# A change to a kernel

A Trainium2 kernel in raw Bass. Each change is traced through the code before it is run; then its result is given, and at the end why.

## The inputs

The reference program's inputs, by name, type and shape:

~~~text
x: float32 [4096, 256]
adj: float32 [4096, 4096]
L0_gnn_weight: float32 [256, 256]
L0_gnn_bias: float32 [256]
L0_ffn_Wg: float32 [256, 8]
L0_ffn_bg: float32 [8]
L0_ffn_W1: float32 [8, 256, 256]
L0_ffn_b1: float32 [8, 256]
L0_ffn_W2: float32 [8, 256, 256]
L0_ffn_b2: float32 [8, 256]
L1_gnn_W: float32 [256, 256]
L1_gnn_b: float32 [256]
L1_ffn_router_w: float32 [256, 8]
L1_ffn_Wg: float32 [8, 256, 512]
L1_ffn_Wu: float32 [8, 256, 512]
L1_ffn_Wd: float32 [8, 512, 256]
L1_ffn_Sg: float32 [256, 512]
L1_ffn_Su: float32 [256, 512]
L1_ffn_Sd: float32 [512, 256]
~~~

## The kernel

This version passes the check below. Parts that the changes do not touch are left out, as marked.

~~~python
from contextlib import ExitStack
import concourse.bass as bass
from concourse import mybir
F32 = mybir.dt.float32
F16 = mybir.dt.float16
I32 = mybir.dt.int32
ALU = mybir.AluOpType
ACT = mybir.ActivationFunctionType
AX = mybir.AxisListType.X
P = 128
N = 4096
D = 256
E = 8
TOPK = 2
KD = D // P
NB = N // P
GB = 4
NG = NB // GB
BK = 2
NQ = NB // BK
RING = 4
GR = GB * P
SW = 2 * D + 2
TR = 2 * P
TILES = TOPK * N // TR + E
NSH = N // TR
# ... lines 27 to 33 stand in the diff
B0 = 2 * (KD * H0 + H0 // P * D)
EW0 = B0 + H0 + D
EW1 = 2 * (2 * KD * H1 + H1 // P * D)
LN_S = 2.0 ** 11
W_S = 2.0 ** 8
S_S = 2.0 ** 8
A_S = 2.0 ** 8
H_S = 2.0 ** 6
# ... lines 42 to 45 left out
class Count:
    def __init__(self, eng, sem, base):
        self.eng, self.sem, self.base, self.n = eng, sem, base, 0
    def inc(self, ins):
        ins.then_inc(self.sem, 1)
        self.n += 1
# ... lines 52 to 59 stand in the diff
        def sb(name, shape, dt):
            return ctx.enter_context(nc.sbuf_tensor(name, shape, dt))
        def sem(name):
            return ctx.enter_context(nc.semaphore(name))
        ps = ctx.enter_context(nc.psum_tensor("ps", [P, 8, 512], F32))
        TB, MB = 4, 6
# ... lines 66 to 68 left out
        xres = sb("xres", [P, NB, D], F32)
        wshared = sb("wshared", [P, EW1], F16)
# ... lines 71 to 73 left out
        before = sb("before", [P, P], F16)
# ... lines 75 to 85 left out
        adjh = arena[:, W_SREG + W_AF:W_G].bitcast(F16).rearrange("p (s v k r) -> p s v k r", s=RING, v=2, k=BK)
        w0 = arena[:, W_G:W_G + E * EW0 // 2].bitcast(F16)
# ... lines 88 to 97 stand in the diff
        o += 1024
# ... lines 99 to 105 stand in the diff
        stt = sb("stt", [P, GB, 6], F32)
        mv = sb("mv", [P, GB, 2], F32)
        ve = sb("ve", [P, GB], F32)
        rstd = sb("rstd", [P, GB], F32)
        deg = sb("deg", [P, NB], F32)
        sscale = sb("sscale", [P, NB], F32)
# ... lines 112 to 118 stand in the diff
        rk = sb("rk", [P, GB, E], F32)
        run = sb("run", [P, E], F32)
        rank = sb("rank", [P, 2, GB], F32)
        xif = sb("xif", [P, 2, GB], F32)
        xidx = sb("xidx", [P, 2, GB], I32)
# ... lines 124 to 137 left out
        tsel = sb("tsel", [P, TILES], F32)
        rowi = sb("rowi", [P, TILES], I32)
# ... lines 140 to 149 stand in the diff
        stage_hi, stage_lo = sem("stage_hi"), sem("stage_lo")
        adj_in = [sem(f"adj_in{i}") for i in range(RING)]
        adj_hi, adj_lo, adj_used = sem("adj_hi"), sem("adj_lo"), sem("adj_used")
        acc_done, acc_read = sem("acc_done"), sem("acc_read")
        dv, yi_taken, carrier = sem("dve_steps"), sem("result_rows_taken"), sem("carrier")
        ve_ready, rstd_ready = sem("ve_ready"), sem("rstd_ready")
        t_ready, xhi, xlo = sem("t_ready"), sem("xhi"), sem("xlo")
        biased = sem("biased")
        tp_done, xT_done = sem("tp_done"), sem("xT_done")
        mm_done, s_hi, s_lo = sem("mm_done"), sem("s_hi"), sem("s_lo")
        mask_ready, rank_done = sem("mask_ready"), sem("rank_done")
        idx_ready, scat, rows_free = sem("idx_ready"), sem("scattered"), sem("rows_free")
        pool_set, pool_cst, x2_mid, deg_pow = sem("pool_set"), sem("pool_cst"), sem("x2_mid"), sem("deg_pow")
        xs_out = sem("xs_out")
        tables, diff_ready, exp_ready, wt_ready = sem("tables"), sem("diff_ready"), sem("exp_ready"), sem("wt_ready")
        deg_ready, dis_ready = sem("deg_ready"), sem("dis_ready")
        padded = sem("padded")
        xg_in = [sem(f"xg_in{i}") for i in range(RING)]
        turned, xT_ready = sem("turned"), sem("xT_ready")
        g_done, u_done, down_done = sem("g_done"), sem("u_done"), sem("down_done")
# ... lines 170 to 176 stand in the diff
            if not isinstance(v, int) or v > 0:
                eng.wait_ge(s, v)
        def settled(eng):
            eng.sem_inc(carrier, 1)
# ... lines 181 to 198 left out
        STATIC = FIRST + SECOND
        BIAS_AT = len(STATIC)
        BIASES = [(1 + i % 2, a["b1"] if i < 2 else a["b2"], i % 2) for i in range(4)]
        NSTAT = len(STATIC) + 4
        EXP0 = NSTAT
        EXP1 = EXP0 + E
# ... lines 205 to 209 left out
        def sview(slot, k, h):
            return stage[:, slot, 0:k * h].rearrange("p (k h) -> p k h", k=k)
# ... lines 212 to 277 left out
        def _(sp):
# ... lines 279 to 310 left out
            for q in range(2, RING):
# ... lines 312 to 326 stand in the diff
                    v1, v2 = a["W1"][e:e + 1], a["W2"][e:e + 1]
                else:
                    v1, v2 = a["W1"][bass.ds(e, 1)], a["W2"][bass.ds(e, 1)]
                for m, v in enumerate((v1, v2)):
                    sp.dma_start(stage[:, 0, m * 512:(m + 1) * 512].rearrange("p (k h) -> p k h", k=KD),
                                 v.rearrange("o (k p) h -> p (o k) h", p=P)).then_inc(stage_in[0], 16)
            def graph(L):
                if L == 1:
                    for q in range(RING):
                        load_adj(L, 0, q)
                    for s in range(RING):
                        sp.wait_ge(y_out[s], 32 * TILES // RING)
                    load_results(0, 0, 0)
                    sp.wait_ge(yg_in[0], 16)
# ... lines 341 to 346 left out
                if L == 0:
                    for n in range(len(FIRST), len(FIRST) + 3):
# ... lines 349 to 358 stand in the diff
                        if q == 6 and L == 0:
                            load_expert0(g - 1)
                        if q == 11 and L == 1:
                            store_shared_rows(g - 1)
# ... lines 363 to 371 stand in the diff
                sp.wait_ge(xlo, g + (NG * 3 + 1))
                sp.dma_start(xs[bass.ds(g * GR, GR), :].rearrange("(b p) c -> p b c", p=P), rows[:, 0, :, 0:2 * D]).then_inc(xs_out, 16)
# ... lines 374 to 423 stand in the diff
                with sp.Fori(r0 + 1, r0 + TILES // RING) as r:
                    load_tiles(L, False, r)
# ... lines 426 to 429 left out
            def store_out(j):
                dst = out[bass.ds(j * GR, GR), :].rearrange("(b p) d -> p b d", p=P)
                src = xres[:, bass.ds(j * GB, GB), :]
                sp.wait_ge(yg_used, j + (NG + 1))
# ... lines 434 to 446 left out
        def _(act):
# ... lines 448 to 479 left out
            def support_round(L, jj, h):
                j = 2 * jj + h
                c = j + 2 * NG * L
                first = isinstance(j, int) and j == 0
                if not first:
                    support_adj(L, jj, 2 * h)
                copy_xT(c, 0)
                copy_xT(c, 1)
                support_hi(L, j, 0)
                copy_xT(c, 2)
                support_hi(L, j, 1)
                copy_xT(c, 3)
                if not (isinstance(j, int) and j == NG - 1):
                    norm_hi(c + 1, 1 - h)
                support_hi(L, j, 2)
                if not first:
                    support_adj(L, jj, 2 * h + 1)
                support_hi(L, j, 3)
# ... lines 498 to 502 left out
            def graph(L):
# ... lines 504 to 523 left out
                def group(g, q, static):
# ... lines 525 to 528 left out
                    if q == 9:
# ... lines 530 to 535 stand in the diff
                            split_static(act, n, "hi") if n < NSTAT else split_expert0(act, 0, "hi")
# ... lines 537 to 539 left out
                with act.Fori(2 - L, NG) as g:
                    for q in range(NQ):
# ... lines 542 to 552 stand in the diff
                    need(act, g_done, T - 1)
                else:
                    need(act, u_done, 2 * T - 2 * (TILES + 1))
                nc.scalar.copy(xTe[:, p, :], psTe[p]).then_inc(xT_ready, 1)
            def unit_hidden(L, n, p):
                act.wait_ge(g_done, n + 1)
                if L == 0:
                    need(act, hl_ready, n - 1)
                    nc.scalar.activation(hf[:, p, :], ps[:, p, :], ACT.Gelu,
                                         scale=1 / (LN_S * W_S)).then_inc(h_ready, 1)
# ... lines 563 to 569 left out
            def experts(L):
                T0, rounds = TILES * L, (TILES + NSH * L) // RING
                nu = 1 + L
                def round_of(r, e=None, nxt=True):
                    for u in range(RING):
                        T = 4 * r + u
                        for q in range(nu):
                            if q == 0 and (nxt or u < RING - 1):
                                tile_xT(L, T + 1, (u + 1) % 2)
                            unit_hidden(L, unit(L, T, q), (u * nu + q) % 2)
# ... lines 580 to 589 stand in the diff
                        round_of(r + r0, 2 * r)
                    r0 += NSH // RING - 1
# ... lines 592 to 599 left out
        def _(pe):
# ... lines 601 to 646 left out
            def support_round(L, jj, h):
                j = 2 * jj + h
                c = j + 2 * NG * L
                def k_before(i):
                    if not (isinstance(j, int) and j == 0):
                        k_block(L, j - 1, 1 - h, i)
                turn(c, 0, h)
                turn(c, 1, h)
                k_before(0)
                support_mm(L, c, j, 0)
                turn(c, 2, h)
                support_mm(L, c, j, 1)
                k_before(1)
                turn(c, 3, h)
                support_mm(L, c, j, 2)
                k_before(2)
                support_mm(L, c, j, 3)
                k_before(3)
# ... lines 665 to 681 left out
            def graph(L):
# ... lines 683 to 692 left out
                with pe.Fori(1, NG) as g:
                    for q in range(NQ):
# ... lines 695 to 704 left out
                        for kk in range(BK):
                            b = q * BK + kk
                            mm = graph_k(L, q % RING, kk, b, b == 0, b == NB - 1,
# ... lines 708 to 713 stand in the diff
                route_scores(L, NG - 1, 2)
                route_ranks(L, NG - 1)
            def tile_turn(T, r, u):
                pe.wait_ge(xg_in[u], 16 * r + 16)
                need(pe, xT_ready, T - 1)
                for v in range(2 * KD):
                    for b in range(2):
                        mm = pe.transpose(psTe[u % 2][:, v * TR + b * P:v * TR + (b + 1) * P],
                                          xg[:, u, b, v * P:(v + 1) * P], ident[:, :])
                mm.then_inc(turned, 1)
# ... lines 724 to 745 left out
            def unit_up(L, T, tp, q, up_, w, off):
                n = unit(L, T, q)
                if q == 0:
                    pe.wait_ge(xT_ready, T + 1)
                if L == 0:
                    need(pe, h_ready, n - 1)
                    hidden(up_, tp, w, off, H0, q, off + B0).then_inc(g_done, 1)
                else:
                    need(pe, sg_ready, n - (TILES + 1))
                    hidden(up_, tp, w, off, H1, q, None).then_inc(g_done, 1)
                    need(pe, h_ready, n - 1)
                    hidden(2 + up_, tp, w, off + c1, H1, q, None).then_inc(u_done, 1)
# ... lines 758 to 781 left out
            def experts(L):
                base = TILES * L
                last = base + TILES + (NSH if L else 0)
# ... lines 785 to 798 stand in the diff
                                unit_down(L, T - 1, (u - 1) % 2, nu - 1, (i - 1) % 2, *of[u])
                def routed(r, rr, nxt=True):
                    regs = experts_of(L, rr)
                    round_of(r, [(w, c) for c in regs], True, nxt)
# ... lines 803 to 817 stand in the diff
                    pe.wait_ge(tables, 2)
                    pe.wait_ge(stage_lo, EXP1 + 3 * E)
                    regs = experts_of(1, 0, 1)
# ... lines 821 to 823 left out
                regs = routed(last // RING - 1, TILES // RING - 1, False)
# ... lines 825 to 828 left out
            experts(1)
# ... lines 830 to 838 stand in the diff
                return ap.rearrange("p (n o) -> p n o", o=1).to_broadcast(shape)
            def adj_lo_of(L, n, s):
                dve.wait_ge(adj_hi, n + 1)
                v.scalar_tensor_tensor(adjh[:, s, 1], adjf[:, s], A_S, adjh[:, s, 0], ALU.mult,
                                       ALU.subtract).then_inc(adj_lo, 1)
            def norm_stats(st, blk, c):
                settled(dve)
                for i in range(GB):
                    ins = v.bn_stats(stt[:, i, :], xres[:, bass.ds(blk + i, 1), :])
# ... lines 848 to 855 left out
            def norm_rows(st, blk, c):
                dve.wait_ge(rstd_ready, c + 1)
                need(dve, xlo, c)
                for i in range(GB):
                    ins = v.tensor_scalar(tn[:, i, :], xres[:, bass.ds(blk + i, 1), :].rearrange("p o d -> p (o d)"),
                                          mv[:, i, 0:1], rstd[:, i:i + 1], ALU.subtract, ALU.mult)
                ins.then_inc(t_ready, 1)
            def norm_lo(c, slot):
                dve.wait_ge(xhi, c + 1)
                v.scalar_tensor_tensor(rows[:, slot, :, D:2 * D], tn[:, :, :], LN_S, rows[:, slot, :, 0:D], ALU.mult,
                                       ALU.subtract).then_inc(xlo, 1)
            def support_lo(L, j, i):
                b = GB * j + i
                dve.wait_ge(s_hi, NB * L + GB * j + (i + 1))
                v.scalar_tensor_tensor(Sx[:, bass.ds(b, 1), D + 2:2 * D + 2], ps[:, MB + i % 2:MB + i % 2 + 1, 0:D],
                                       sscale[:, bass.ds(b, 1)], Sx[:, bass.ds(b, 1), 0:D], ALU.mult,
# ... lines 872 to 889 stand in the diff
                j = 2 * jj + h
                c = j + 2 * NG * L
                first = isinstance(j, int) and j == 0
                more = not (isinstance(j, int) and j == NG - 1)
                if not first:
# ... lines 895 to 901 stand in the diff
                    norm_rows(None, GB * (j + 1), c + 1)
                support_lo(L, j, 1)
                if more:
                    norm_lo(c + 1, 1 - h)
                support_lo(L, j, 2)
                if not first:
                    adj_lo_of(L, 2 * j + (L * NBUN + 1), 2 * h + 1)
                support_lo(L, j, 3)
            def route_read(L, g):
# ... lines 911 to 918 left out
                dve.wait_ge(acc_read, GB * g + (NB * L + GB))
            def route_choose(L, g, st):
                dve.wait_ge(mm_done, GB * (g + (2 * L + 1) * NG) + GB)
                shp = [P, GB, E]
# ... lines 923 to 926 left out
                else:
                    st.inc(v.tensor_scalar(lg[:, :, :], raw, sc, None, ALU.mult))
# ... lines 929 to 937 stand in the diff
                    st.wait()
                    st.inc(v.tensor_reduce(rr[:, c, :], eqt[:, :, :], AX, ALU.max))
                    st.wait()
                    st.inc(v.tensor_tensor(oh[:, c, gs, :], bc(desc[:, :], shp, 1), bc(rr[:, c, :], shp, 2),
                                           ALU.is_equal))
                    st.wait()
                    if c == 0:
# ... lines 945 to 950 stand in the diff
                shp = [P, GB, E]
                st.inc(v.tensor_tensor(rk[:, :, :], psR[:, 0:GB * E].rearrange("p (b e) -> p b e", b=GB),
                                       bc(run[:, :], shp, 1), ALU.add))
                st.wait()
                st.inc(v.tensor_tensor(run[:, :], psR[:, GB * E:(GB + 1) * E], run[:, :], ALU.add))
                for c in range(TOPK):
                    st.inc(v.tensor_tensor(eqt[:, :, :], rk[:, :, :], oh[:, c, gs, :], ALU.mult))
                    st.wait()
                    st.inc(v.tensor_reduce(rank[:, c, :], eqt[:, :, :], AX, ALU.add))
                    st.wait()
# ... lines 961 to 965 left out
            def route(L, g, part):
                c = g + (2 * L + 1) * NG
                b0 = AT[L]["route"] + LR * g
# ... lines 969 to 975 left out
                elif part == 3:
# ... lines 977 to 986 stand in the diff
                    st.inc(ins)
                    st.wait()
# ... lines 989 to 1006 left out
                do(v.tensor_scalar(woff[:, :, 1:RING + 1], of_round, float(E - 1), float(ew), ALU.min, ALU.mult))
# ... lines 1008 to 1025 stand in the diff
                    adj_lo_of(L, L * NBUN, 0)
                    adj_lo_of(L, L * NBUN + 1, 1)
# ... lines 1028 to 1035 stand in the diff
                    for n in range(len(FIRST)):
                        split_static(dve, n, "lo")
# ... lines 1038 to 1047 left out
                with dve.Fori(1, NG // 2 - 1) as jj:
                    support_round(L, jj, 0)
                    support_round(L, jj, 1)
                support_round(L, NG // 2 - 1, 0)
# ... lines 1052 to 1058 stand in the diff
                        split_expert0(dve, g - 1, "lo")
                    adj_lo_of(L, layer_bundle(L, g, q), q % RING)
# ... lines 1061 to 1066 left out
                with dve.Fori(2 - L, NG) as g:
                    for q in range(NQ):
# ... lines 1069 to 1077 stand in the diff
                need(dve, hl_ready, n - 1)
                v.scalar_tensor_tensor(hf[:, p, :], ps[:, 2 + p, :], 1 / (LN_S * W_S), sg[:, p, :], ALU.mult,
                                       ALU.mult).then_inc(h_ready, 1)
            def unit_lo(n, p):
                dve.wait_ge(hh_ready, n + 1)
                v.scalar_tensor_tensor(hs[:, p, 1, :], hf[:, p, :], H_S, hs[:, p, 0, :], ALU.mult,
                                       ALU.subtract).then_inc(hl_ready, 1)
# ... lines 1085 to 1091 stand in the diff
                if rr is None:
                    x_b = xres[:, bass.ds(2 * T - 2 * TILES, 2), :]
# ... lines 1094 to 1100 stand in the diff
                nu = 1 + L
                ahead = NSH // RING if L else 0
                def round_of(r, shared, prev, e=None):
                    for u in range(RING):
                        T = 4 * r + u
                        for q in range(nu):
                            i = nu * u + q
                            n = unit(L, T, q)
                            if L:
                                unit_mul(n, i % 2)
                            if q == 0 and not shared:
                                result_rows(T, r - ahead, u)
                            unit_lo(n, i % 2)
                            if q == 0:
                                before_ = prev if u == 0 else "shared" if shared else "routed"
                                if before_ == "shared":
                                    tile_y(L, T - 1, (u - 1) % RING)
                                elif before_ == "routed":
                                    tile_y(L, T - 1, (u - 1) % RING, r - ahead - (1 if u == 0 else 0))
                            if e is not None and i % 4 < 3:
# ... lines 1121 to 1126 stand in the diff
                round_of(r0, False, "shared" if L else None)
                with dve.Fori(r0 + 1, rend) as r:
                    round_of(r, False, "routed")
                tile_y(L, RING * rend - 1, RING - 1, rend - 1 - ahead)
            dve.wait_ge(pool_cst, 1)
            v.memset(zeros[:, :], 0.0).then_inc(cst, 1)
            v.memset(sscale[:, :], S_S / (LN_S * W_S))
            v.memset(escale[:, :], 1 / (S_S * A_S))
            v.memset(mk[:, :, :], 0.0)
            v.memset(run[:, :], 0.0)
            v.memset(Sx[:, :, D:D + 2], 1.0)
# ... lines 1138 to 1141 left out
            v.tensor_copy(ltf[:, :, :], lti[:, :, :]).then_inc(cst, 1)
            dve.wait_ge(cst, 2)
            v.tensor_scalar(ltf[:, :, :], ltf[:, :, :], 0.0, None, ALU.is_gt).then_inc(cst, 1)
            dve.wait_ge(cst, 3)
            graph(0)
            experts(0)
            graph(1)
# ... lines 1149 to 1158 stand in the diff
            pool.sem_inc(rows_free, 1)
            g_.memset(ident[:, :], 0.0)
# ... lines 1161 to 1164 left out
            g_.memset(neghalf[:, :], -0.5).then_inc(pool_set, 1)
# ... lines 1166 to 1170 left out
            g_.iota(desci[:, :], [[-1, E]], base=E, channel_multiplier=0)
# ... lines 1172 to 1178 stand in the diff
                g_.tensor_tensor(rstd[:, :], ve[:, :], neghalf[:, 0:GB], ALU.pow).then_inc(rstd_ready, 1)
            def add_bias(L, j):
                pool.wait_ge(t_ready, j + 2 * NG * L + 1)
                x4 = xres[:, bass.ds(GB * j, GB), :]
                g_.tensor_tensor(x4, x4, bias[L][:, :].rearrange("p (o d) -> p o d", o=1).to_broadcast([P, GB, D]),
                                 ALU.add).then_inc(biased, 1)
            def scatters(L, g):
# ... lines 1186 to 1210 stand in the diff
                    scatters(L, g)
                if L == 0:
                    pool.wait_ge(deg_ready, 1)
                    g_.tensor_tensor(deg[:, :], deg[:, :], neghalf[:, 0:NB], ALU.pow).then_inc(deg_pow, 1)
            def scatter_result(L, t, u):
# ... lines 1216 to 1222 stand in the diff
                t0 = (TILES + NSH) * L
# ... lines 1224 to 1226 left out
                for s in range(RING):
                    pool.wait_ge(y_out[s], 32 * TILES * (L + 1) // RING)
# ... lines 1229 to 1249 left out
~~~

## The check

Each version is built for the chip and then run in the instruction-level simulator with its race detector on. The run must end, and the outputs must be finite and agree with the reference within bounds. A version can fail by a data race, a semaphore race, a deadlock, NaN or inf, wrong values, a read of memory that it has not written, or a refusal by the build. The simulator fills memory that was never written with NaN and refuses most reads of bytes that still belong to an earlier tile. The race detector takes semaphore waits and drains, with what follows from them, as order. Queue order serves between TensorE's matmuls and transposes, except in the row-tile case below; on another engine it does not order a compute instruction's write after an earlier compute instruction's read, whatever the distance. It also counts as data races, when nothing orders them, two engines on one PSUM bank and 32-partition quadrant, reads included; two matmuls from different row tiles of one tiling mode into one bank and quadrant; and two Pool instructions in which different Q7 cores both read or both write the same 16 partitions, the cores being counted from each operand's start partition. A wait on an engine's compute instruction covers its earlier compute instructions. Most reads of SBUF or PSUM bytes last written under another tensor's name are refused, padding included.

## Change 1, to the kernel above

~~~diff
--- before.py
+++ after.py
@@ -27,7 +27,7 @@
 REGION = N + TR
 SPARE = E * REGION
 XROWS = SPARE + E * TR
-RW = 2 * D + 2
+RW = 2 * D + 4
 YROWS = TOPK * N + 2 * E * TR
 H0 = 256
 H1 = 512
@@ -52,8 +52,8 @@
     def wait(self):
         self.eng.wait_ge(self.sem, self.base + self.n)
 def build(nc, a, out):
-    xd = [nc.dram_tensor(f"expert_rows{L}", (XROWS, RW), F16, kind="Internal").ap() for L in (0, 1)]
-    yd = [nc.dram_tensor(f"expert_out{L}", (YROWS, D), F32, kind="Internal").ap() for L in (0, 1)]
+    xd = nc.dram_tensor("expert_rows", (XROWS, RW), F16, kind="Internal").ap()
+    yd = nc.dram_tensor("expert_out", (YROWS, D), F32, kind="Internal").ap()
     xs = nc.dram_tensor("shared_rows", (N, 2 * D), F16, kind="Internal").ap()
     zpad = nc.dram_tensor("padding_rows", (E * TR, RW), F16, kind="Internal").ap()
     with ExitStack() as ctx:
@@ -88,10 +88,10 @@
         w1 = arena[:, 0:E * EW1 // 2].bitcast(F16)
         stage = sb("stage", [P, 3, 1024], F32)
         ROWS = 2 * GB * RW // 2
-        fb = sb("fb", [P, 3 * 1024 + 8 + RING * RW + 1024], F32)
-        sg = fb[:, 0:1024].rearrange("p (s c) -> p s c", s=2)
+        sg = sb("sg", [P, 2, 512], F32)
+        hf = sb("hf", [P, 2, 512], F32)
+        fb = sb("fb", [P, ROWS + 1024 + RING * RW + 1024], F32)
         rows = fb[:, 0:ROWS].bitcast(F16).rearrange("p (s b c) -> p s b c", s=2, b=GB)
-        hf = fb[:, 1024:2048].rearrange("p (s c) -> p s c", s=2)
         o = ROWS
         tn = fb[:, o:o + 1024].rearrange("p (b c) -> p b c", b=GB)
         hs = fb[:, o:o + 1024].bitcast(F16).rearrange("p (s v c) -> p s v c", s=2, v=2)
@@ -99,7 +99,7 @@
         xg = fb[:, o:o + RING * RW].bitcast(F16).rearrange("p (s b c) -> p s b c", s=RING, b=2)
         o += RING * RW
         xTe = fb[:, o:o + 1024].bitcast(F16).rearrange("p (s c) -> p s c", s=2)
-        xT = xTe[:, 0].rearrange("p (s c) -> p s c", s=2)
+        xT = xTe[:, 1].rearrange("p (s c) -> p s c", s=2)
         yo = [v.rearrange("p (s b c) -> p s b c", s=RING, b=2)
               for v in (arena[:, 0:2048], arena[:, E * EW1 // 2:E * EW1 // 2 + 2048])]
         yg = arena[:, W_G:W_G + 4096].rearrange("p (s b j c) -> p s b j c", s=2, b=GB, j=TOPK)
@@ -112,7 +112,7 @@
         escale = sb("escale", [P, NB], F32)
         lg = sb("lg", [P, GB, E], F32)
         eqt = sb("eqt", [P, GB, E], F32)
-        m12 = sb("m12", [P, 2, NB], F32)
+        m12 = sb("m12", [P, 2, GB], F32)
         rr = sb("rr", [P, 2, GB], F32)
         oh = sb("oh", [P, 2, NB, E], F32)
         mk = sb("mk", [P, GB + 1, E], F16)
@@ -140,10 +140,12 @@
         woff = sb("woff", [P, TILES // RING, 8], I32)
         padi = sb("padi", [P, E], I32)
         tokidx = sb("tokidx", [P, TOPK, NB], I32)
-        padcol = sb("padcol", [P, 4 * E], I32)
+        padcol = sb("padcol", [P, 4 * E, 2], I32)
         yi = sb("yi", [P, RING, 2], I32)
-        wt = sb("wt", [P, 3, NB], F32)
-        zeros = sb("zeros", [P, 2 * D], F16)
+        wt = sb("wt", [P, 2, GB], F32)
+        et = sb("et", [P, GB], F32)
+        yw = sb("yw", [P, RING, 2], F32)
+        zeros = sg[:, 0, 0:D].bitcast(F16)
         x_in = [sem(f"x_in{i}") for i in range(4)]
         bias_in, cst = sem("bias_in"), sem("cst")
         stage_in = [sem(f"stage_in{i}") for i in range(3)]
@@ -170,7 +172,7 @@
         sg_ready, h_ready, hh_ready, hl_ready, y_ready = (sem(n) for n in ("sg_ready", "h_ready", "hh_ready", "hl_ready", "y_ready"))
         y_out = [sem(f"y_out{i}") for i in range(RING)]
         yg_in = [sem(f"yg_in{i}") for i in range(2)]
-        yg_used, rows_indexed, w0_zeroed = sem("yg_used"), sem("rows_indexed"), sem("bias_columns_zeroed")
+        yg_used, yg_summed, rows_indexed, w0_zeroed = sem("yg_used"), sem("yg_summed"), sem("rows_indexed"), sem("bias_columns_zeroed")
         out_done = sem("out_done")
         block = ctx.enter_context(nc.Block())
         def need(eng, s, v):
@@ -312,15 +314,17 @@
                 load_adj(0, 0, q)
             load_x(2, 2 * GB, 4 * GB)
             load_x(3, 4 * GB, NB)
-            def fixed_pads():
-                col = padcol[:, :].bitcast(F16).rearrange("p (e c) -> p e c", c=2)
-                z = zeros[:, :].rearrange("p (o c) -> p o c", o=1).to_broadcast([P, 2 * E, 2 * D])
-                sp.wait_ge(cst, 3)
-                for dst, half in ((zpad, 0), (xd[0][SPARE:, :], 1), (xd[1][SPARE:, :], 1)):
-                    d = dst.rearrange("(e p) c -> p e c", p=P)
-                    sp.dma_start(d[:, :, 0:2 * D], z).then_inc(padded, 16)
-                    with nc.allow_non_contiguous_dma(reason="one index per row"):
-                        sp.dma_start(d[:, :, 2 * D:RW], col[:, 2 * half * E:2 * (half + 1) * E]).then_inc(padded, 16)
+            def fixed_pads(i):
+                if i == 0:
+                    sp.wait_ge(cst, 3)
+                dst = (zpad if i < 4 else xd[SPARE:, :]).rearrange("(e p) c -> p e c", p=P)
+                e0 = 4 * (i % 4)
+                z = zeros[:, :].rearrange("p (o c) -> p o c", o=1).to_broadcast([P, 4, 2 * D])
+                sp.dma_start(dst[:, e0:e0 + 4, 0:2 * D], z).then_inc(padded, 16)
+                if i % 4 == 3:
+                    col = padcol[:, 2 * E * (i // 4):2 * E * (i // 4 + 1), :].bitcast(F16)
+                    with nc.allow_non_contiguous_dma(reason="one index and weight per row"):
+                        sp.dma_start(dst[:, :, 2 * D:RW], col).then_inc(padded, 16)
             def load_expert0(e):
                 sp.wait_ge(stage_lo, e + EXP0)
                 if isinstance(e, int):
@@ -349,10 +353,11 @@
                         load_static(n)
                     for q in range(NQ):
                         load_adj(0, 1, q)
+                        if q % 2:
+                            fixed_pads(q // 2)
                         for n, at in LOAD_AT.items():
                             if at == q:
                                 load_static(n) if n < NSTAT else load_expert0(0)
-                    fixed_pads()
                 with sp.Fori(2 - L, NG) as g:
                     for q in range(NQ):
                         load_adj(L, g, q)
@@ -363,9 +368,11 @@
                 if L == 0:
                     load_expert0(E - 1)
                 if L == 1:
+                    sp.wait_ge(xs_out, 16 * (NG - 1) + 1)
+                    load_tiles(1, True, 0)
                     store_shared_rows(NG - 1)
             def load_results(L, j, s):
-                src = yd[L][bass.ds(j * (TOPK * GR), TOPK * GR), :].rearrange("(b p j) d -> p b j d", p=P, j=TOPK)
+                src = yd[bass.ds(j * (TOPK * GR), TOPK * GR), :].rearrange("(b p j) d -> p b j d", p=P, j=TOPK)
                 need(sp, yg_used, j + (NG * L - 1))
                 sp.dma_start(yg[:, s], src).then_inc(yg_in[s], 16)
             def store_shared_rows(g):
@@ -374,50 +381,48 @@
             def pads(L):
                 sp.wait_ge(tables, L + 1)
                 if L == 0:
-                    sp.wait_ge(padded, 16 * 6)
+                    sp.wait_ge(padded, 16 * 10)
                 _, regs = nc.values_load_multi_w_load_instructions(
                     padi[0:1, :], engines=(mybir.EngineType.SP,), min_val=0, max_val=SPARE,
                     skip_runtime_bounds_check_because=IN_RANGE)
                 for e, r in enumerate(regs):
-                    sp.dma_start(xd[L][bass.ds(r, TR), :], zpad[e * TR:(e + 1) * TR, :]).then_inc(padded, 16)
+                    sp.dma_start(xd[bass.ds(r, TR), :], zpad[e * TR:(e + 1) * TR, :]).then_inc(padded, 16)
                 sp.wait_ge(rows_free, NG * (L + 1) + 1)
-                sp.wait_ge(padded, 16 * (6 + E * (L + 1)))
-            def load_tiles(L, shared, r, weights=lambda u: None):
+                sp.wait_ge(padded, 16 * (10 + E * (L + 1)))
+            def load_tiles(L, shared, r, weights=None):
                 base = 0 if L == 0 else TILES
                 if not shared:
                     _, regs = nc.values_load_multi_w_load_instructions(
                         rowi[0:1, bass.ds(r * RING - (NSH if L else 0), RING)], engines=(mybir.EngineType.SP,),
                         min_val=0, max_val=XROWS - TR, skip_runtime_bounds_check_because=IN_RANGE)
                 for u in range(RING):
-                    src = xs[bass.ds((4 * r + u) * TR, TR), :] if shared else xd[L][bass.ds(regs[u], TR), :]
+                    src = xs[bass.ds((4 * r + u) * TR, TR), :] if shared else xd[bass.ds(regs[u], TR), :]
                     if shared or isinstance(r, int):
                         need(sp, turned, 4 * r + (u + base - RING + 1))
                     else:
                         sp.wait_ge(yi_taken, 4 * r + (u - RING + 1 + (TILES - NSH if L else 0)))
                     sp.dma_start(xg[:, u, :, 0:2 * D if shared else RW],
                                  src.rearrange("(b p) c -> p b c", p=P)).then_inc(xg_in[u], 16)
-                    weights(u)
+                    if weights:
+                        weights(u, r)
             def experts(L):
                 if L == 1:
                     sp.wait_ge(xs_out, 16 * NG + 1)
-                    sp.wait_ge(s_lo, 2 * NB)
-                    sp.wait_ge(acc_done, 2 * NB)
-                    def shared_round(r):
-                        def weights(u):
-                            for i in (2 * u, 2 * u + 1):
-                                m, k2 = i % 4, i // 4
-                                if m == 3:
-                                    continue
-                                e = 2 * r + k2
-                                k = KD if m < 2 else H1 // P
-                                src = a[("Wg", "Wu", "Wd")[m]][bass.ds(e, 1)].rearrange("o (k p) h -> p (o k) h", p=P)
-                                first = isinstance(e, int) and e == 0
-                                sp.wait_ge(stage_lo, EXP1 if first else 3 * e + (EXP1 - 2 + m))
-                                sp.dma_start(sview(m, k, 1024 // k), src).then_inc(stage_in[m], 16)
+                    def weights(u, r):
+                        for i in (2 * u, 2 * u + 1):
+                            m, k2 = i % 4, i // 4
+                            if m == 3:
+                                continue
+                            e = 2 * r + k2
+                            k = KD if m < 2 else H1 // P
+                            src = a[("Wg", "Wu", "Wd")[m]][bass.ds(e, 1)].rearrange("o (k p) h -> p (o k) h", p=P)
+                            first = isinstance(e, int) and e == 0
+                            sp.wait_ge(stage_lo, EXP1 if first else 3 * e + (EXP1 - 2 + m))
+                            sp.dma_start(sview(m, k, 1024 // k), src).then_inc(stage_in[m], 16)
+                    for u in range(RING):
+                        weights(u, 0)
+                    with sp.Fori(1, NSH // RING) as r:
                         load_tiles(1, True, r, weights)
-                    shared_round(0)
-                    with sp.Fori(1, NSH // RING) as r:
-                        shared_round(r)
                 pads(L)
                 r0 = (NSH if L else 0) // RING
                 load_tiles(L, False, r0)
@@ -530,6 +535,8 @@
                         route_xT(L, g - 1, 2)
                     if q == 12 and L == 0 and not static:
                         split_expert0(act, g - 1, "hi")
+                    if q == 12:
+                        route_exp(L, g - 1)
                     adj_split(L, g, q)
                     for n in static:
                         if SPLIT_AT[n] == q:
@@ -542,11 +549,15 @@
                         group(g, q, ())
                 if L == 0:
                     split_expert0(act, E - 1, "hi")
+                if L == 1:
+                    tile_xT(1, TILES, 0)
                 route_hi(L, NG - 1)
                 route_xT(L, NG - 1, 0)
                 route_xT(L, NG - 1, 2)
-                act.wait_ge(diff_ready, L + 1)
-                nc.scalar.activation(wt[:, 2, :], wt[:, 0, :], ACT.Exp).then_inc(exp_ready, 1)
+                route_exp(L, NG - 1)
+            def route_exp(L, g):
+                act.wait_ge(diff_ready, g + (NG * L + 1))
+                nc.scalar.activation(et[:, :], et[:, :], ACT.Exp).then_inc(exp_ready, 1)
             def tile_xT(L, T, p):
                 act.wait_ge(turned, T + 1)
                 if L == 0:
@@ -580,10 +591,9 @@
                             i = nu * u + q
                             if e is not None and i % 4 < 3:
                                 split_expert1(act, e + i // 4, i % 4, "hi")
-                tile_xT(L, T0, 0)
+                if L == 0:
+                    tile_xT(L, T0, 0)
                 r0 = T0 // RING
-                if L == 1:
-                    act.wait_ge(rows_free, 2 * NG + 1)
                 round_of(r0, 0 if L else None)
                 if L == 1:
                     with act.Fori(1, NSH // RING) as r:
@@ -708,6 +718,11 @@
                                          GB * g + (NB * L - GB + 1) if b == 0 else None)
                         if q < NQ - 1:
                             mm.then_inc(adj_used, 1)
+                if L == 1:
+                    tile_turn(TILES, TILES // RING, 0)
+                    pe.wait_ge(acc_read, 2 * NB)
+                    for q in range(2):
+                        unit_up(1, TILES, 0, q, q, wshared, 0)
                 route_turn(L, NG - 1, 0)
                 route_scores(L, NG - 1, 0)
                 route_turn(L, NG - 1, 2)
@@ -785,14 +800,15 @@
                 nu = 1 + L
                 pe.wait_ge(idx_ready, NG * (L + 1))
                 w = w1 if L else w0
-                def round_of(r, of, prev, nxt=True):
+                def round_of(r, of, prev, nxt=True, started=False):
                     for u in range(RING):
                         T = 4 * r + u
                         if nxt or u < RING - 1:
                             tile_turn(T + 1, r + (u + 1) // RING, (u + 1) % RING)
                         for q in range(nu):
                             i = nu * u + q
-                            unit_up(L, T, u % 2, q, i % 2, *of[u + 1])
+                            if not (started and u == 0):
+                                unit_up(L, T, u % 2, q, i % 2, *of[u + 1])
                             if q:
                                 unit_down(L, T, u % 2, q - 1, (i - 1) % 2, *of[u + 1])
                             elif u or prev:
@@ -803,15 +819,15 @@
                     return regs
                 sh = [(wshared, 0)] * (RING + 1)
                 r0 = base // RING
-                pe.wait_ge(acc_read, NB * (L + 1))
-                tile_turn(base, r0, 0)
-                if L == 0:
+                if L == 0:
+                    pe.wait_ge(acc_read, NB)
+                    tile_turn(base, r0, 0)
                     pe.wait_ge(tables, 1)
                     pe.wait_ge(stage_lo, EXP1)
                     regs = experts_of(0, 0, 1)
                     round_of(r0, [(w, c) for c in regs], False)
                 else:
-                    round_of(r0, sh, False)
+                    round_of(r0, sh, False, started=True)
                     with pe.Fori(r0 + 1, r0 + NSH // RING) as r:
                         round_of(r, sh, True)
                     r0 += NSH // RING
@@ -830,9 +846,9 @@
         @block.vector
         def _(dve):
             v = nc.vector
-            LS, LC, LP = 2, 12, 8
-            LR = LS + LC + LP
-            LE = (17, 17)
+            LS, LC, LP, LWT = 2, 12, 8, 2
+            LR = LS + LC + LP + LWT
+            LE = (15, 15)
             def bc(ap, shape, at):
                 if at == 1:
                     return ap.rearrange("p (o n) -> p o n", o=1).to_broadcast(shape)
@@ -872,18 +888,17 @@
                                        ALU.subtract).then_inc(s_lo, 1)
             at0 = NG * (LS + LR) + LE[0]
             AT = [dict(sup=L * at0, route=L * at0 + NG * LS, end=L * at0 + NG * (LS + LR)) for L in (0, 1)]
-            def combine(L, jj, h):
+            def combine(L, jj, h, summed):
                 j = 2 * jj + h
-                dve.wait_ge(yg_in[h], 16 * jj + 16 * (1 + NG // 2 * L))
-                for c in range(TOPK):
-                    for i in range(GB):
-                        x_i = xres[:, bass.ds(GB * j + i, 1), :].rearrange("p o d -> p (o d)")
-                        ins = v.scalar_tensor_tensor(x_i, yg[:, h, i, c, :], wt[:, c, bass.ds(GB * j + i, 1)], x_i,
-                                                     ALU.mult, ALU.add)
-                    if c == 0:
-                        ins.then_inc(x2_mid, 1)
-                        dve.wait_ge(x2_mid, j + 1 + NG * L)
-                ins.then_inc(yg_used, 1)
+                x4 = xres[:, bass.ds(GB * j, GB), :]
+                if summed:
+                    dve.wait_ge(yg_summed, j)
+                    v.tensor_tensor(x4, x4, yg[:, h, :, 0, :], ALU.add).then_inc(yg_used, 1)
+                else:
+                    dve.wait_ge(yg_in[h], 16 * jj + 16 * (1 + NG // 2 * L))
+                    v.tensor_tensor(x4, x4, yg[:, h, :, 0, :], ALU.add).then_inc(x2_mid, 1)
+                    dve.wait_ge(x2_mid, j + 1 + (1 if L else 0))
+                    v.tensor_tensor(x4, x4, yg[:, h, :, 1, :], ALU.add).then_inc(yg_used, 1)
                 if L == 0:
                     dve.wait_ge(yg_used, j + 1)
             def support_round(L, jj, h):
@@ -895,7 +910,7 @@
                     adj_lo_of(L, 2 * j + L * NBUN, 2 * h)
                 if more:
                     if L == 1:
-                        combine(0, jj + h, 1 - h)
+                        combine(0, jj + h, 1 - h, True)
                     norm_stats(Count(dve, dv, AT[L]["sup"] + 2 * (j + 1)), GB * (j + 1), c + 1)
                 support_lo(L, j, 0)
                 if more:
@@ -929,9 +944,9 @@
                 st.wait()
                 gs = bass.ds(GB * g, GB)
                 for c in range(TOPK):
-                    st.inc(v.tensor_reduce(m12[:, c, gs], lg[:, :, :], AX, ALU.max))
+                    st.inc(v.tensor_reduce(m12[:, c, :], lg[:, :, :], AX, ALU.max))
                     st.wait()
-                    mb = m12[:, c, gs].rearrange("p (n o) -> p n o", o=1).to_broadcast(shp)
+                    mb = m12[:, c, :].rearrange("p (n o) -> p n o", o=1).to_broadcast(shp)
                     st.inc(v.tensor_tensor(eqt[:, :, :], lg[:, :, :], mb, ALU.is_equal))
                     st.wait()
                     st.inc(v.tensor_tensor(eqt[:, :, :], eqt[:, :, :], bc(desc[:, :], shp, 1), ALU.mult))
@@ -945,6 +960,14 @@
                         st.inc(v.scalar_tensor_tensor(lg[:, :, :], oh[:, 0, gs, :], -FAR, lg[:, :, :], ALU.mult, ALU.add))
                         st.wait()
                 v.tensor_tensor(mk[:, 0:GB, :], oh[:, 0, gs, :], oh[:, 1, gs, :], ALU.add).then_inc(mask_ready, 1)
+                v.tensor_tensor(et[:, :], m12[:, 1, :], m12[:, 0, :], ALU.subtract).then_inc(diff_ready, 1)
+            def route_weights(L, g, st):
+                dve.wait_ge(exp_ready, g + (NG * L + 1))
+                st.inc(v.tensor_scalar(wt[:, 1, :], et[:, :], 1.0, None, ALU.add))
+                st.wait()
+                st.inc(v.reciprocal(wt[:, 0, :], wt[:, 1, :]))
+                st.wait()
+                v.tensor_tensor(wt[:, 1, :], et[:, :], wt[:, 0, :], ALU.mult).then_inc(wt_ready, 1)
             def route_place(L, g, st):
                 dve.wait_ge(rank_done, g + (NG * L + 1))
                 gs = bass.ds(GB * g, GB)
@@ -977,10 +1000,14 @@
                     st = Count(dve, dv, b0 + LS)
                     route_choose(L, g, st)
                     assert st.n == LC, st.n
-                else:
+                elif part == 4:
                     st = Count(dve, dv, b0 + LS + LC)
                     route_place(L, g, st)
                     assert st.n == LP, st.n
+                else:
+                    st = Count(dve, dv, b0 + LS + LC + LP)
+                    route_weights(L, g, st)
+                    assert st.n == LWT, st.n
             def route_end(L):
                 st = Count(dve, dv, AT[L]["end"])
                 def do(ins):
@@ -1008,18 +1035,9 @@
                 do(v.tensor_copy(woff[:, 1:, 0:1], woff[:, :TILES // RING - 1, RING:RING + 1]))
                 v.scalar_tensor_tensor(padi[:, :], e9[:, 0:E], float(REGION), run[:, :], ALU.mult,
                                        ALU.add).then_inc(tables, 1)
-                v.tensor_tensor(wt[:, 0, :], m12[:, 1, :], m12[:, 0, :], ALU.subtract).then_inc(diff_ready, 1)
-                dve.wait_ge(exp_ready, L + 1)
-                do(v.tensor_scalar(wt[:, 1, :], wt[:, 2, :], 1.0, None, ALU.add))
-                do(v.reciprocal(wt[:, 0, :], wt[:, 1, :]))
-                v.tensor_tensor(wt[:, 1, :], wt[:, 2, :], wt[:, 0, :], ALU.mult).then_inc(wt_ready, 1)
                 if L == 0:
                     v.memset(run[:, :], 0.0)
                     v.tensor_scalar(deg[:, :], deg[:, :], 1 / A_S, EPS_DEG, ALU.mult, ALU.add).then_inc(deg_ready, 1)
-                    dve.wait_ge(deg_pow, 1)
-                    v.tensor_scalar(sscale[:, :], deg[:, :], S_S / (LN_S * W_S), None, ALU.mult)
-                    v.tensor_scalar(escale[:, :], deg[:, :], 1 / (S_S * A_S), None, ALU.mult).then_inc(dis_ready, 1)
-                    dve.wait_ge(dis_ready, 1)
                 assert st.n == LE[L], st.n
             def graph(L):
                 def two_adj():
@@ -1028,8 +1046,12 @@
                 if L == 0:
                     dve.wait_ge(x_in[0], 16)
                 else:
+                    dve.wait_ge(deg_pow, 1)
+                    v.tensor_scalar(sscale[:, :], deg[:, :], S_S / (LN_S * W_S), None, ALU.mult)
+                    v.tensor_scalar(escale[:, :], deg[:, :], 1 / (S_S * A_S), None, ALU.mult).then_inc(dis_ready, 1)
+                    dve.wait_ge(dis_ready, 1)
                     two_adj()
-                    combine(0, 0, 0)
+                    combine(0, 0, 0, False)
                 norm_stats(Count(dve, dv, AT[L]["sup"]), 0, 2 * NG * L)
                 norm_rows(None, 0, 2 * NG * L)
                 if L == 0:
@@ -1052,7 +1074,7 @@
                 support_round(L, NG // 2 - 1, 1)
                 dve.wait_ge(biased, NG * (L + 1))
                 def group(g, q, static):
-                    for part, pos in enumerate((3, 5, 7, 10, 11)):
+                    for part, pos in enumerate((3, 5, 7, 10, 11, 12)):
                         if q == pos:
                             route(L, g - 1, part)
                     if q == 13 and L == 0 and not static:
@@ -1069,9 +1091,10 @@
                         group(g, q, ())
                 if L == 0:
                     split_expert0(dve, E - 1, "lo")
-                for part in range(5):
+                for part in range(6):
                     route(L, NG - 1, part)
-                route_end(L)
+                if L == 0:
+                    route_end(L)
             def unit_mul(n, p):
                 dve.wait_ge(u_done, n - (TILES - 1))
                 dve.wait_ge(sg_ready, n - (TILES - 1))
@@ -1085,7 +1108,9 @@
             def result_rows(T, rr, u):
                 dve.wait_ge(turned, T + 1)
                 need(dve, y_out[u], 32 * rr)
-                v.tensor_copy(yi[:, u, :], xg[:, u, :, 2 * D:RW].bitcast(I32)).then_inc(yi_taken, 1)
+                row_end = xg[:, u, :, 2 * D:RW]
+                v.tensor_copy(yw[:, u, :], row_end[:, :, 2:4].bitcast(F32))
+                v.tensor_copy(yi[:, u, :], row_end[:, :, 0:2].bitcast(I32)).then_inc(yi_taken, 1)
             def tile_y(L, T, u, rr=None):
                 dve.wait_ge(down_done, unit(L, T, L) + 1)
                 src = ps[:, MB + u % 2, :].rearrange("p (b d) -> p b d", b=2)
@@ -1094,7 +1119,11 @@
                     v.scalar_tensor_tensor(x_b, src, 1 / (H_S * W_S), x_b, ALU.mult, ALU.add).then_inc(y_ready, 1)
                 else:
                     need(dve, y_out[u], 32 * rr)
-                    v.tensor_scalar(yo[L][:, u], src, 1 / (H_S * W_S), None, ALU.mult).then_inc(y_ready, 1)
+                    dve.wait_ge(yi_taken, RING * rr + u + 1)
+                    for b in range(2):
+                        ins = v.tensor_scalar(yo[L][:, u, b], src[:, b], yw[:, u, b:b + 1], 1 / (H_S * W_S),
+                                              ALU.mult, ALU.mult)
+                    ins.then_inc(y_ready, 1)
             def experts(L):
                 T0 = TILES * L
                 r0, rend = T0 // RING, (T0 + TILES + NSH * L) // RING
@@ -1121,6 +1150,7 @@
                                 split_expert1(dve, e + i // 4, i % 4, "lo")
                 if L:
                     round_of(r0, True, None, 0)
+                    route_end(1)
                     with dve.Fori(1, NSH // RING) as r:
                         round_of(r + r0, True, "shared", 2 * r)
                     r0 += NSH // RING
@@ -1149,10 +1179,10 @@
             experts(1)
             dve.wait_ge(y_ready, 2 * TILES + NSH)
             for h in range(2):
-                combine(1, 0, h)
+                combine(1, 0, h, False)
             with dve.Fori(1, NG // 2) as jj:
                 for h in range(2):
-                    combine(1, jj, h)
+                    combine(1, jj, h, False)
         @block.gpsimd
         def _(pool):
             g_ = nc.gpsimd
@@ -1172,7 +1202,8 @@
             g_.iota(e9i[:, :], [[1, E + 1]], base=0, channel_multiplier=0)
             g_.iota(tioi[:, :], [[1, TILES]], base=0, channel_multiplier=0)
             g_.iota(tokidx[:, :, :], [[1, TOPK], [TOPK * P, NB]], base=0, channel_multiplier=TOPK)
-            g_.iota(padcol[:, :], [[P, 4 * E]], base=TOPK * N, channel_multiplier=1)
+            g_.memset(padcol[:, :, 1], 0)
+            g_.iota(padcol[:, :, 0], [[P, 4 * E]], base=TOPK * N, channel_multiplier=1)
             g_.iota(lti[:, :, :], [[1, E], [-1, E]], base=0, channel_multiplier=0).then_inc(pool_cst, 1)
             def norm(c):
                 pool.wait_ge(ve_ready, c + 1)
@@ -1186,25 +1217,43 @@
                 pool.wait_ge(xlo, g + ((2 * L + 1) * NG + 1))
                 settled(pool)
                 g_.tensor_copy(rows[:, 1, :, 0:2 * D], rows[:, 0, :, 0:2 * D])
-                g_.tensor_copy(rows[:, :, :, 2 * D:RW].bitcast(I32).rearrange("p s b o -> p s (b o)"),
-                               tokidx[:, :, bass.ds(GB * g, GB)]).then_inc(rows_indexed, 1)
+                g_.tensor_copy(rows[:, :, :, 2 * D:2 * D + 2].bitcast(I32).rearrange("p s b o -> p s (b o)"),
+                               tokidx[:, :, bass.ds(GB * g, GB)])
+                pool.wait_ge(wt_ready, g + (NG * L + 1))
+                settled(pool)
+                g_.tensor_copy(rows[:, :, :, 2 * D + 2:RW].bitcast(F32).rearrange("p s b o -> p s (b o)"),
+                               wt[:, :, :]).then_inc(rows_indexed, 1)
                 pool.wait_ge(rows_indexed, g + (NG * L + 1))
                 pool.wait_ge(idx_ready, g + (NG * L + 1))
                 settled(pool)
                 for c in range(TOPK):
                     for i in range(GB):
-                        g_.indirect_dma_start(xd[L][:, :], bass.IndirectOffsetOnAxis(xidx[:, c, i:i + 1], axis=0),
+                        g_.indirect_dma_start(xd[:, :], bass.IndirectOffsetOnAxis(xidx[:, c, i:i + 1], axis=0),
                                               rows[:, c, i, :], None).then_inc(scat, 16)
                 pool.wait_ge(scat, 16 * 2 * GB * (g + (NG * L + 1)))
                 pool.sem_inc(rows_free, 1)
+            def sum_results(jj, h):
+                pool.wait_ge(yg_in[h], 16 * jj + 16)
+                settled(pool)
+                g_.tensor_tensor(yg[:, h, :, 0, :], yg[:, h, :, 0, :], yg[:, h, :, 1, :],
+                                 ALU.add).then_inc(yg_summed, 1)
             def graph(L):
                 norm(2 * NG * L)
                 if L == 0:
                     g_.memset(w0.rearrange("p (e c) -> p e c", e=E)[:, :, B0:EW0], 0.0).then_inc(w0_zeroed, 1)
                     pool.wait_ge(bias_in, 16 * 3)
-                with pool.Fori(0, NG - 1) as j:
+                else:
+                    sum_results(0, 1)
+                def support_round(jj, h, last=False):
+                    j = 2 * jj + h
                     add_bias(L, j)
                     norm(j + (2 * NG * L + 1))
+                    if L == 1 and not last:
+                        sum_results(jj + 1, h)
+                with pool.Fori(0, NG // 2 - 1) as jj:
+                    support_round(jj, 0)
+                    support_round(jj, 1)
+                support_round(NG // 2 - 1, 0, True)
                 add_bias(L, NG - 1)
                 with pool.Fori(0, NG) as g:
                     norm(g + (2 * L + 1) * NG)
@@ -1216,7 +1265,7 @@
                 pool.wait_ge(y_ready, t + 1)
                 settled(pool)
                 for b in range(2):
-                    g_.indirect_dma_start(yd[L][:, :], bass.IndirectOffsetOnAxis(yi[:, u, b:b + 1], axis=0),
+                    g_.indirect_dma_start(yd[:, :], bass.IndirectOffsetOnAxis(yi[:, u, b:b + 1], axis=0),
                                           yo[L][:, u, b, :], None).then_inc(y_out[u], 16)
             for L in (0, 1):
                 graph(L)
~~~

### Trace

1. The hunks, in order.
- `RW` goes from 514 to 516: an fp32 weight follows the index.
- `xd` and `yd` become one DRAM tensor each for both layers.
- `sg` and `hf` leave `fb`; `xT` moves to `xTe[:, 1]`.
- `m12` and `wt` shrink to one group; `et`, `yw` are new; `padcol` gains a column; `zeros` aliases `sg`.
- New semaphore `yg_summed`.
- SP: `fixed_pads(i)` is split, `padded` waits use 10; shared round 0 loads early; waits on `s_lo` and `acc_done` are removed.
- ACT: `route_exp` runs per group; `tile_xT(1, TILES, 0)` moves early; the `rows_free` wait is removed.
- PE: `tile_turn` and two `unit_up` move into `graph(1)`; flag `started`.
- DVE: `LWT`, `LE`, new `combine`, `route_weights`; `route_end` loses the weight block and the scale block; `yw` scales `yo`; `route_end(1)` moves.
- Pool: `padcol` memset, `wt` copied into `rows`, `sum_results`, support loop in pairs.

2. Layout. `ROWS` = 2064 words. `rows` takes 0..2064, `tn`/`hs` 2064..3088, `xg` 3088..5152, `xTe` 5152..6176, and `fb` has 2064+1024+2064+1024 = 6176. A row is 1032 bytes and the weight sits at byte 1028, both multiples of 4. Growth is about 6.8 KiB per partition. The size of `arena` is left out, so the total cannot be formed.

3. Pads. Odd q of 16 gives i = 0..7: eight zero DMAs plus two column DMAs (i = 3, 7), 10 in all, matching `16 * 10`. `col` is [P, 16, 4] halves, as is `dst[:, :, 512:516]`. `cst >= 3` covers the memset of `zeros`, and through `pool_cst` both `padcol` writes. Could ACT overwrite `sg` under these reads? Its first write is in layer 1, behind `pads(0)`'s wait on `padded` and the tile loads that follow.

4. Shared `xd`, `yd`. Layer 1 scatters wait on `xlo` from DVE, which has passed `turned` for all 40 tiles of layer 0, and `turned` follows `xg_in`. Layer 0 result loads are consumed through `yg_in` or `yg_summed` before DVE gives any layer 1 `y_ready`. Both reuses are ordered.

5. Weights per group. DVE writes `et` at q = 10 (`diff_ready` g+1), ACT waits for it at q = 12, DVE waits on `exp_ready` g+1 at its q = 12. The next write of `et` or `m12` comes after several `st.wait()` on later DVE instructions, which cover the earlier reads. `route_weights` has two `st.inc`, equal to `LWT`; 17 − 2 = 15 equals `LE`. Pool reads `wt` before `rows_indexed`, hence before the scatters and `rows_free`. The DVE-side or ACT-side wait on `rows_free` is in lines left out; `route_place` needs it for `xidx`, and `route_weights` follows `route_place`.

6. `combine` and `sum_results`. Pool sums j = 1, then j = 2..7 for jj = 0..2, so `yg_summed` reaches j at block j, the value DVE waits for. `x2_mid` is 1 after `combine(0, 0, 0, False)`; in layer 1, j = 0 raises it to 2 and waits 2, j = 7 raises it to 9 and waits 9. The reload of a slot waits on `yg_used`, which follows the Pool sum. Is there a cycle? The sum of j = 2 needs the load that needs `yg_used >= 1`, already given; `norm(18)` comes after it on Pool and needs `combine` of j = 2. No cycle forms. The loop still gives 7 `norm` and 8 `add_bias`.

7. Early shared tile. SP waits `xs_out >= 113` with seven stores issued; 113 agrees with the old 129 less one store. The loads read `xs` rows 0..1023, apart from rows 3584..4095 of the last store. `need(sp, turned, 37..40)` is met by layer 0. PE waits `xg_in[0] >= 176`, the eleventh load. ACT copies into `xTe[:, 0]`, which `xT` no longer shares. `unit_up` waits `xT_ready >= 41`, so that copy out of `psTe[0]` ends before `route_turn`. Banks 0..3 are written after `acc_read >= 64`. `xTe[:, 1]` is rewritten after `turned >= 42`, which covers `route_scores`. The bank of `psTe` is defined in lines left out.

8. Removed waits on SP and ACT. `xs_out >= 129` implies `xlo` of the last group, after `acc_read >= 64` in `route_read`, so the weight loads and the splits into `w1` still follow the graph. `rows_free` guarded `sg` and `hf` over `rows`, an overlap that is gone. `weights(u, 0)` waits at most `stage_lo >= EXP1 + 3`, given at i = 2 of the first round, on tile 41, which is already loaded.

9. `yw`. `tile_y` waits `yi_taken >= 4*rr + u + 1`: 1 for tile 0, 40 for tile 39, 41 for the first routed tile of layer 1 (rr = 10). That increment sits on the copy after the `yw` copy and covers it. The rewrite of `yw[:, u]` waits `y_out[u] >= 32*rr`, which follows `y_ready` of the tile four back.

10. The block removed from `route_end`, and its waits. Before the change the order on DVE was: the `padi` instruction, which reads `run[:, :]` and increments `tables`; the subtract with `diff_ready`; `dve.wait_ge(exp_ready, L + 1)`; two `do(...)` steps, each ending in `st.wait()`; the multiply with `wt_ready`; then the memset. Those waits lay on later instructions and so covered the read of `run`. After the change the lines are adjacent:
`v.scalar_tensor_tensor(padi[:, :], e9[:, 0:E], float(REGION), run[:, :], ALU.mult, ALU.add).then_inc(tables, 1)`
`if L == 0: v.memset(run[:, :], 0.0)`
Does anything order the write after the read? The last `do` precedes the `padi` instruction. DVE does not wait on `tables` between the two, and no drain stands there. The check states that on an engine other than TensorE queue order does not order a write after an earlier read, at any distance. The 32 bytes per partition of `run` are read and then written with no order, once, in `route_end(0)` at the end of `graph(0)`.

11. Moved scale block. `deg_pow >= 1` precedes the reads of `deg`, and `dis_ready` is waited on before DVE continues. The writes of `sscale` and `escale` come after all the waits of `experts(0)`. `route_end(1)` has no memset and adds no such pair.

12. Weighing. The counts, layouts and moved starts of steps 2 to 9 close on printed lines or depend on lines left out. A refusal for space would come earlier, but nothing printed establishes it. The pair in step 10 is unordered on every schedule and is reached at the end of the first graph layer, before any layer 1 code runs. The forecast is a data race on `run`, between the `padi` instruction and the memset.

Verdict before the run: it fails with a data race (chance of passing: 6 in 100).

### Result

The version produced NaN or inf.

~~~text
NonfiniteError: fb has 4 nan elements, 0.006056201550387597%
~~~

## Trying a fix

The percentage gives 4 / 66048 elements, and 66048 is 128 × 516: one fp16 row block, `rows[:, c, i, :]`, which lies in `fb`. The change puts an fp32 weight in its last two halves, and `indirect_dma_start` reads it as fp16. The low half holds mantissa bits; 2046 of 65536 patterns are fp16 NaN, about four in 128 rows. The index halves stay below 12288. `load_tiles` moves the same halves. A repair needs finite fp16 fields: carry the weight as a rounded half plus a remainder half, and add them into `yw`. Retyping the DMA would leave arbitrary bits in fp16 rows. This scatter precedes `route_end(0)`, so the run cannot have cleared step 10's `run` pair; a wait on `tables` closes that too.

~~~diff
--- before.py
+++ after.py
@@ -145,4 +145,5 @@
         wt = sb("wt", [P, 2, GB], F32)
         et = sb("et", [P, GB], F32)
+        wthl = sb("wthl", [P, 2, 2, GB], F16)
         yw = sb("yw", [P, RING, 2], F32)
         zeros = sg[:, 0, 0:D].bitcast(F16)
@@ -847,5 +848,5 @@
         def _(dve):
             v = nc.vector
-            LS, LC, LP, LWT = 2, 12, 8, 2
+            LS, LC, LP, LWT = 2, 12, 8, 4
             LR = LS + LC + LP + LWT
             LE = (15, 15)
@@ -968,5 +969,10 @@
                 st.inc(v.reciprocal(wt[:, 0, :], wt[:, 1, :]))
                 st.wait()
-                v.tensor_tensor(wt[:, 1, :], et[:, :], wt[:, 0, :], ALU.mult).then_inc(wt_ready, 1)
+                st.inc(v.tensor_tensor(wt[:, 1, :], et[:, :], wt[:, 0, :], ALU.mult))
+                st.wait()
+                st.inc(v.tensor_copy(wthl[:, 0, :, :], wt[:, :, :]))
+                st.wait()
+                v.scalar_tensor_tensor(wthl[:, 1, :, :], wt[:, :, :], 1.0, wthl[:, 0, :, :], ALU.mult,
+                                       ALU.subtract).then_inc(wt_ready, 1)
             def route_place(L, g, st):
                 dve.wait_ge(rank_done, g + (NG * L + 1))
@@ -1037,4 +1043,5 @@
                                        ALU.add).then_inc(tables, 1)
                 if L == 0:
+                    dve.wait_ge(tables, 1)
                     v.memset(run[:, :], 0.0)
                     v.tensor_scalar(deg[:, :], deg[:, :], 1 / A_S, EPS_DEG, ALU.mult, ALU.add).then_inc(deg_ready, 1)
@@ -1110,5 +1117,5 @@
                 need(dve, y_out[u], 32 * rr)
                 row_end = xg[:, u, :, 2 * D:RW]
-                v.tensor_copy(yw[:, u, :], row_end[:, :, 2:4].bitcast(F32))
+                v.tensor_tensor(yw[:, u, :], row_end[:, :, 2], row_end[:, :, 3], ALU.add)
                 v.tensor_copy(yi[:, u, :], row_end[:, :, 0:2].bitcast(I32)).then_inc(yi_taken, 1)
             def tile_y(L, T, u, rr=None):
@@ -1222,6 +1229,6 @@
                 pool.wait_ge(wt_ready, g + (NG * L + 1))
                 settled(pool)
-                g_.tensor_copy(rows[:, :, :, 2 * D + 2:RW].bitcast(F32).rearrange("p s b o -> p s (b o)"),
-                               wt[:, :, :]).then_inc(rows_indexed, 1)
+                g_.tensor_copy(rows[:, :, :, 2 * D + 2], wthl[:, 0, :, :])
+                g_.tensor_copy(rows[:, :, :, 2 * D + 3], wthl[:, 1, :, :]).then_inc(rows_indexed, 1)
                 pool.wait_ge(rows_indexed, g + (NG * L + 1))
                 pool.wait_ge(idx_ready, g + (NG * L + 1))
~~~

Both weight halves are now finite fp16 numbers whose sum differs from the weight by about 2^-25 at most, and padding rows keep zeros. `LWT` becomes 4 to match four `st.inc` calls; `wthl` adds 32 bytes per partition. Pool reads `wthl` after `wt_ready`, and its rewrite stands where that of `wt` stood. The wait on `tables` covers the read of `run`. The risk is a later fault in the early shared tile or Pool sums, hidden so far, or in a left-out line. Chance of passing: 72 in 100.

The patched version passed the check.

The pass confirms that finite halves satisfy the check (not run on a chip). The patch gives up the exact fp32 weight, and if the copy is a memcpy, as the next section has it, the patch only quiets the check: a chip would meet no fault in the NaN halves. "A repair needs finite fp16 fields" is too strong: a 32-bit view at both DMAs was another place, since two finite halves never form an fp32 NaN. "2^-25 at most" is false: for weights above 0.5 the remainder's rounding can reach 2^-24. "This scatter precedes" is only likely, since the message names neither the layer nor the group.

## Why change 1 failed

The rule comes from the message: the DMA's source is tested for NaN in the dtype of its view. Before the change the row end held indices alone, so both halves were finite.

The Trainium skill, "DMA: Bandwidth & Descriptors", describes an ordinary copy as a memcpy that casts only when the dtypes differ, so only the checker objects to such bits (not run on a chip).

The trace in hindsight. Step 2 checked the new field for alignment only: "A row is 1032 bytes and the weight sits at byte 1028, both multiples of 4." Step 5 looked at the `wt` copy for order only. Both assumed that arbitrary bits may travel under an F16 view. The printed `bitcast(F32)` write and the F16 read `rows[:, c, i, :]` of the same bytes showed that such bits do travel so; that the simulator refuses them is known from the message. Step 12's "close on printed lines or depend on lines left out" fails for the same field.

Step 10's unordered pair on `run` stands under the check's stated rule, and the patched version does not have it: it adds `dve.wait_ge(tables, 1)` before the memset. No run tested that pair alone. Step 12 ranked it first, but group 0's scatter waits on that group's `xlo`, `wt_ready`, `rows_indexed` and `idx_ready`, while `route_end(0)` follows the routing of all eight groups.

Step 2's growth recounts to 6832 bytes, about 6.7 KiB rather than 6.8.

To carry over. When a change packs a 32-bit value into a row that a DMA moves under an F16 view, work out whether either 16-bit half can have all five exponent bits set; small non-negative integers cannot, the low mantissa bits of an fp32 value can, and the simulator reports such a half as NaN where its fraction is not zero. Before ranking a fault found late in a layer, place it against the first use of each new field.
